# A change to a kernel

A Trainium2 kernel in raw Bass. Each change is traced through the code before it is run; then its result is given, and at the end why.

## The inputs

From the reference program:

~~~python
kernel_name = 'mk_seq_postln_d1_jaxref_r8_4a6538'
_drawn_inputs = setup_inputs
def setup_inputs(seed: int=0):
    np.random.seed(seed)
    _w = jnp.asarray
    def _L0_attn_setup():
        import jax, jax.numpy as jnp
        import numpy as np
        D_MODEL = 128
        NUM_HEADS = 16
        HEAD_DIM = D_MODEL // NUM_HEADS
        MAX_SEQ_LEN = 256
        def _rope_tables(seq_len, head_dim):
            inv_freq = 1.0 / 10000.0 ** (jnp.arange(0, head_dim, 2, dtype=jnp.float32) / head_dim)
            pos = jnp.arange(seq_len, dtype=jnp.float32)
            freqs = jnp.einsum('i,j->ij', pos, inv_freq)
            return (jnp.cos(freqs), jnp.sin(freqs))
        def _apply_rope(x, cos_half, sin_half):
            x_even = x[..., ::2]
            x_odd = x[..., 1::2]
            rot_even = x_even * cos_half - x_odd * sin_half
            rot_odd = x_even * sin_half + x_odd * cos_half
            return jnp.stack([rot_even, rot_odd], axis=-1).reshape(x.shape)
        key = jax.random.key(seed)
        ks = jax.random.split(key, 9)
        B, S = (2, 256)
        glorot = lambda k: jax.random.normal(k, (D_MODEL, D_MODEL), dtype=jnp.float32) * (1.0 / np.sqrt(D_MODEL))
        return {'x': jax.random.normal(ks[0], (B, S, D_MODEL), dtype=jnp.float32), 'wq': glorot(ks[1]), 'bq': jnp.zeros((D_MODEL,), jnp.float32), 'wk': glorot(ks[2]), 'bk': jnp.zeros((D_MODEL,), jnp.float32), 'wv': glorot(ks[3]), 'bv': jnp.zeros((D_MODEL,), jnp.float32), 'wo': glorot(ks[4]), 'bo': jnp.zeros((D_MODEL,), jnp.float32)}
    _L0_attn_in = _L0_attn_setup()
    def _L0_ffn_setup():
        import jax, jax.numpy as jnp
        import numpy as np
        H = 128
        E = 8
        B, S = (4, 256)
        key = jax.random.key(seed)
        k1, k2, k3, k4 = jax.random.split(key, 4)
        x = jax.random.normal(k1, (B, S, H), dtype=jnp.float32)
        wg = jax.random.normal(k2, (H, E), dtype=jnp.float32) * 0.02
        W = jax.random.normal(k3, (E, H, H), dtype=jnp.float32) * 0.02
        b = jax.random.normal(k4, (E, H), dtype=jnp.float32) * 0.02
        return {'x': x, 'wg': wg, 'W': W, 'b': b}
    _L0_ffn_in = _L0_ffn_setup()
    _d = {'L0_attn_x': _L0_attn_in['x'], 'L0_attn_wq': _L0_attn_in['wq'], 'L0_attn_bq': _L0_attn_in['bq'], 'L0_attn_wk': _L0_attn_in['wk'], 'L0_attn_bk': _L0_attn_in['bk'], 'L0_attn_wv': _L0_attn_in['wv'], 'L0_attn_bv': _L0_attn_in['bv'], 'L0_attn_wo': _L0_attn_in['wo'], 'L0_attn_bo': _L0_attn_in['bo'], 'L0_ffn_wg': _L0_ffn_in['wg'], 'L0_ffn_W': _L0_ffn_in['W'], 'L0_ffn_b': _L0_ffn_in['b']}
    _x0 = _d['L0_attn_x']
    _d['L0_attn_x'] = jax.random.normal(jax.random.fold_in(jax.random.key(seed), 1), (16, 256, 128), dtype=_x0.dtype)
    del _x0
    return _d
def setup_inputs(seed=0):
    import zlib
    import numpy as np
    out = dict(_drawn_inputs(seed))
    spreads = {'L0_attn_bq': (0.0, 0.456),
     'L0_attn_bk': (0.0, 0.573),
     'L0_attn_bv': (0.0, 0.1),
     'L0_attn_bo': (0.0, 0.1)}
    factors = {'L0_ffn_b': 8.0}
    for name, (base, spread) in spreads.items():
        noise = np.random.default_rng([zlib.crc32(name.encode()), seed]).standard_normal(out[name].shape)
        drawn = base * np.exp(spread * noise) if base else spread * noise
        out[name] = jnp.asarray(drawn.astype(out[name].dtype))
    for name, factor in factors.items():
        out[name] = (out[name] * factor).astype(out[name].dtype)
    return out
~~~

## The kernel

This version passes the check below. Parts that the changes do not touch are left out, as marked.

~~~python
import numpy as np
import concourse.bass as bass
from concourse import mybir
from contextlib import ExitStack
B, S, D = 16, 256, 128
H, HD = 16, 8
E = 8
TOK_TILES = S // 128
CAPACITY = B * S // E
GROUPS, GH = 4, 4
BLK = 32
NBLK = S // BLK
SCORE_ROWS = GH * 3 * HD
EPS = 1e-5
NEG = -3.0e9
BIG = float(2.0 ** 100)
SCALE = float(1.0 / np.sqrt(np.float32(HD)))
V_PITCH, V_ROW = 160, 640
V_WINDOW = [0, 96, 320, 416]
CHUNKS = [[(j, (2 * h, 2 * h + 1))] for j in range(4) for h in range(2)]
CHUNKS += [[(4, (0, 1, 2, 3))], [(5, (0, 1, 2, 3)), (7, (0, 1, 2, 3))], [(6, (0, 1, 2, 3))]]
NCH = len(CHUNKS)
A_SLOT, B_SLOT, PV_SLOT, SLOTS = 0, 2, 3, NCH + 3
CONSTS = {}
def _layout():
    at = 0
    for name, w in (("ident", 128), ("before", 128), ("cos", S), ("sin", S), ("mask_a", BLK), ("mask_b", BLK),
                    ("stacked", BLK), ("head_cols", 128), ("head_is", GH), ("tie", E), ("max_sel", H)):
        CONSTS[name] = (at, w)
        at += w
    return at
NCONST = _layout()
def width(j):
    return S - BLK * j
# ... lines 35 to 41 left out
def columns_of(chunk):
    return sum(width(j) * len(gs) for j, gs in chunk)
def layer_kernel(nc, x, wq, bq, wk, bk, wv, bv, wo, bo, wg, W, b, const, expert_rows, out):
    f32, fr, bf = mybir.dt.float32, mybir.dt.float32r, mybir.dt.bfloat16
    ALU, ACT, AX = mybir.AluOpType, mybir.ActivationFunctionType, mybir.AxisListType
    x_t = x.rearrange("b (n p) d -> b p n d", p=128)
    out_t = out.rearrange("b (n p) d -> b p n d", p=128)
    shape = [B, GROUPS, GH, 3, HD, S]
    q_parts, k_parts = (nc.dram_tensor(f"{n}_parts", shape, f32, kind="Internal").ap() for n in "qk")
    q_turned, k_turned = (nc.dram_tensor(f"{n}_turned", shape, f32, kind="Internal").ap() for n in "qk")
    with ExitStack() as ctx:
        def sb(name, shape, dt=f32):
            return ctx.enter_context(nc.sbuf_tensor(name, shape, dt))
# ... lines 55 to 59 left out
        def C(name, rows=slice(0, 128)):
            at, w = CONSTS[name]
            return cst[rows, at:at + w]
        w_in = sb("w_in", [128, 5, 128])
        w_hi, w_lo = sb("w_hi", [128, 5, 128], fr), sb("w_lo", [128, 5, 128], fr)
# ... lines 65 to 85 stand in the diff
        x_in = sb("x_in", [128, 2, 128])
        xt_hi = [sb(f"xt_hi{p}", [128, S], fr) for p in range(2)]
        xt_lo = [sb(f"xt_lo{p}", [128, S], fr) for p in range(2)]
        rot = sb("rot", [128, 2, S])
        rot_hi, rot_lo = sb("rot_hi", [128, 2, S], fr), sb("rot_lo", [128, 2, S], fr)
        turn_hi, turn_lo = sb("turn_hi", [128, 2, S], fr), sb("turn_lo", [128, 2, S], fr)
        v_rows = sb("v_rows", [128, 2, 128])
        q_diag = [sb(f"q_diag{p}", [128, GROUPS, GH, S], fr) for p in range(2)]
# ... lines 94 to 112 stand in the diff
        chosen, chosen_f = sb("chosen", [128, 2, E], bf), sb("chosen_f", [128, 2, E])
        seen = sb("seen", [128, E], bf)
        kept, n_kept, gate_kept = sb("kept", [128, 2, E]), sb("n_kept", [128, 2]), sb("gate_kept", [128, 2])
        route = sb("route", [128, S], fr)
        ps_a = [pb(f"ps_a{i}", [128, 512]) for i in range(2)]
        ps_b = [pb(f"ps_b{i}", [128, 512]) for i in range(2)]
# ... lines 119 to 125 stand in the diff
            xt_ready qk_ready v_ready a_ready b_ready pv_ready y_ready x1t_ready logits_ready loc_ready
# ... lines 127 to 133 stand in the diff
        s_ = {n: sem(n) for n in names}
        def after(eng, name, t, per=1, k=0):
            n = t * per + k
            if isinstance(n, int):
                n = min(n, B * per)
                if n <= 0:
                    return
            eng.wait_ge(s_[name], n)
        def of_seq(v, t):
            return v[t] if isinstance(t, int) else v[bass.ds(t, 1)].squeeze(0)
        def diag_block(t, g, j):
            return t[:, g, :, :].rearrange("p h x -> p (h x)")[:, j:GH * S:NBLK]
        def has(t):
            return not isinstance(t, int) or 0 <= t < B
        block = ctx.enter_context(nc.Block())
        def all_steps(eng, step):
            for s in range(-1, 3):
                step(s, s % 2, lambda o: (s + o) // 2)
            with eng.Fori(0, (B - 4) // 2) as u:
                for k in range(2):
# ... lines 154 to 160 stand in the diff
            w = s_["w_loaded"]
            for i, a in ((0, wq), (2, wk), (4, wv)):
# ... lines 163 to 178 stand in the diff
                if has(a):
                    after(sp, "xt_ready", a)
                    sp.dma_start(x_in[:, :, :], of_seq(x_t, a)).then_inc(s_["x_loaded"], 16)
                if has(d):
                    after(sp, "xb_done", d)
                    sp.dma_start(x_res[:, :, :], of_seq(x_t, d)).then_inc(s_["res_loaded"], 16)
                if has(b):
                    after(sp, "pv_ready", b - 2, NCH, NCH)
                    kp, qp = of_seq(k_turned, b), of_seq(q_parts, b)
                    sp.dma_start(q_plain[p][0:SCORE_ROWS, :, :].bitcast(f32), qp.rearrange("g h t d x -> (h t d) g x"))\
                        .then_inc(s_[f"bops_loaded{p}"], 16)
                    for hl in range(GH):
                        sp.dma_start(k_diag[p][24 * hl:24 * hl + 24, :, hl, :].bitcast(f32),
                                     kp[:, hl].rearrange("g t d x -> (t d) g x")).then_inc(s_[f"bops_loaded{p}"], 16)
                if has(e):
                    after(sp, "out_done", e, 1, 1)
                    sp.dma_start(of_seq(out_t, e), y_out[:, :, :]).then_inc(s_["stored"], 16)
                if has(a):
                    for src, name, dsts in ((rot_hi, "rothi_done", ((0, q_parts, 0), (0, q_parts, 2), (1, k_parts, 0), (1, k_parts, 1))),
# ... lines 198 to 200 left out
                        after(sp, name, a, 1, 1)
                        for qk, dst, tau in dsts:
                            sp.dma_start(of_seq(dst, a)[:, :, tau].rearrange("g h d x -> (g h) d x"),
                                         src[:, qk, :].bitcast(f32)).then_inc(s_["parts_written"], 16)
                    after(sp, "parts_written", a, 192, 192)
                    qp, kp = of_seq(q_turned, a), of_seq(k_parts, a)
                    after(sp, "a_ready", a - 2, NCH, NCH)
                    sp.dma_start(k_plain[q][0:SCORE_ROWS, :, :].bitcast(f32), kp.rearrange("g h t d x -> (h t d) g x"))\
                        .then_inc(s_[f"aops_loaded{q}"], 16)
                    for hl in range(GH):
                        sp.dma_start(q_diag[q][24 * hl:24 * hl + 24, :, hl, :].bitcast(f32),
                                     qp[:, hl].rearrange("g t d x -> (t d) g x")).then_inc(s_[f"aops_loaded{q}"], 16)
                if has(b):
                    after(sp, "maxrows_done", b, 1, 1)
                    sp.dma_start(q_plain[p][SCORE_ROWS:128, :, :].bitcast(f32),
                                 max_rows[:, :].bitcast(f32).unsqueeze(1).broadcast_to([32, GROUPS, S]))\
                        .then_inc(s_["maxrows_loaded"], 16)
            all_steps(sp, step)
            after(sp, "out_done", B - 1, 1, 1)
            sp.dma_start(of_seq(out_t, B - 1), y_out[:, :, :]).then_inc(s_["stored"], 16)
            sp.wait_ge(s_["stored"], 16 * B)
        @block.gpsimd
        def _(pool):
            def inverse_deviation(mv, rs, n, d):
                after(pool, f"mv{n}_done", d, 2, 2)
                pool.nop(nofuse=True)
                pool.tensor_scalar(rs[:, :], mv[:, :, 1], EPS, None, ALU.add).then_inc(s_[f"ve{n}_done"], 1)
# ... lines 228 to 234 stand in the diff
                pool.memset(k_diag[p][:, :, :, :].bitcast(f32), 0.0)
                pool.memset(k_plain[p][:, :, :].bitcast(f32), 0.0)
                pool.memset(q_plain[p][:, :, :].bitcast(f32), 0.0).then_inc(s_["ready_pool"], 1)
            pool.memset(seen[:, :], 0.0).then_inc(s_["ready_pool"], 1)
            def step(s, p, half):
                a, b, c, d = s + 1, s, s - 1, s - 2
                if has(d):
                    after(pool, "res_loaded", d, 16, 16)
                    after(pool, "z1_done", d)
                    pool.tensor_tensor(x_bias[:, :, :], x_res[:, :, :],
                                       out_bias[:, :].unsqueeze(1).broadcast_to([128, 2, 128]), ALU.add)\
                        .then_inc(s_["xb_done"], 1)
                    inverse_deviation(mv1, rs1, 1, d)
                if has(a):
                    after(pool, "roped", a, 1, 1)
                    pool.tensor_tensor(rot[:, :, :], rot_c[:, :, :], rot_s[:, :, :], ALU.add).then_inc(s_["rot_done"], 1)
# ... lines 251 to 255 left out
                    pool.tensor_tensor(rot_lo[:, :, :], rot[:, :, :], rot_hi[:, :, :].bitcast(f32), ALU.subtract)\
                        .then_inc(s_["rotlo_done"], 1)
                if has(b):
                    after(pool, "vrows_done", b, 1, 1)
                    after(pool, "pv_ready", b - 2, NCH, NCH)
# ... lines 261 to 265 left out
                    for jj in range(4):
                        for hl in range(GH):
                            dst = v_diag[p][BLK * hl:BLK * hl + BLK, jj:NBLK:4, :].rearrange("p t (g c) -> p t g c", c=V_PITCH)
                            src = v_rows[BLK * jj:BLK * jj + BLK, :, :].rearrange("p t (g c) -> p t g c", g=GROUPS)
                            last = pool.tensor_copy(dst[:, :, :, HD * hl:HD * hl + HD], src[:, :, :, HD * hl:HD * hl + HD])
                    last.then_inc(s_["v_done"], 1)
                    after(pool, "v_done", b, 1, 1)
                if has(d):
                    after(pool, "loc_ready", d, 1, 1)
                    for t in range(TOK_TILES):
                        pool.tensor_tensor(seen[:, :], seen[:, :], chosen[:, t, :], ALU.add).then_inc(s_["seen_done"], 1)
# ... lines 277 to 281 left out
        def _(act):
            act.wait_ge(s_["c_loaded"], 16)
            act.wait_ge(s_["ready_pool"], 3)
            for p in range(2):
                for g in range(GROUPS):
                    last = act.activation(
                        k_diag[p][SCORE_ROWS:128, g, :, :],
                        C("max_sel", slice(SCORE_ROWS, 128))[:, GH * g:GH * g + GH].unsqueeze(2).broadcast_to([32, GH, S]),
                        ACT.Copy)
                last.then_inc(s_["ready_act"], 1)
            def step(s, p, half):
                a, b, c, d = s + 1, s, s - 1, s - 2
                q = 1 - p
                for slot in range(SLOTS):
                    k = slot - B_SLOT
                    if has(c) and 0 <= k < NCH:
                        n = columns_of(CHUNKS[k])
                        after(act, "b_ready", c, NCH, k + 1)
                        after(act, "pv_ready", c, NCH, k + 1 - PR)
                        act.activation(probs[:, k % PR, 0:n], ps_b[k % 2][:, 0:n], ACT.Exp, scale=SCALE)\
                            .then_inc(s_["exp_done"], 1)
                    if slot == 2 and has(a):
                        after(act, "xt_ready", a, 1, 1)
                        after(act, "v_ready", a - 2, 1, 1)
                        act.activation(xt_hi[q][:, :], ps_m[:, 1, 0:S], ACT.Copy).then_inc(s_["xh_done"], 1)
                    if slot == 6 and has(d):
                        after(act, "x1t_ready", d, 1, 1)
                        act.activation(x1t_hi[:, :], ps_n[:, 0:S], ACT.Copy).then_inc(s_["x1h_done"], 1)
                    if slot == 8 and has(b):
                        after(act, "v_ready", b, 1, 1)
                        after(act, "v_done", b)
                        act.activation(v_rows[:, :, :], ps_m[:, 0, 0:256].rearrange("p (t c) -> p t c", t=2), ACT.Copy)\
                            .then_inc(s_["vrows_done"], 1)
                    if slot in (7, 9) and has(a):
                        src, dst, n, m = (rot_hi, turn_hi, "rothi_done", "turnhi_done") if slot == 7 else \
# ... lines 317 to 319 left out
                        act.activation(dst[:, :, :].rearrange("p i (r j) -> p i j r", j=NBLK),
                                       src[:, :, :].bitcast(f32).rearrange("p i (j r) -> p i j r", j=NBLK), ACT.Copy)\
                            .then_inc(s_[m], 1)
                    if slot == 9 and has(d):
                        after(act, "below_done", d, 1, 1)
                        act.activation(e_gate[:, :, :], below[:, :, :], ACT.Exp).then_inc(s_["egate_done"], 1)
# ... lines 326 to 340 stand in the diff
            dve.wait_ge(s_["c_loaded"], 16)
            for p in range(2):
# ... lines 343 to 354 stand in the diff
                    dve.tensor_scalar(dst[:, :, 0], src[:, :, 1], -1.0, None, ALU.mult)
# ... lines 356 to 369 stand in the diff
            dve.tensor_copy(bias_cols[:, :], ps_n[:, 0:5]).then_inc(s_["w_dve"], 1)
            dve.wait_ge(s_["w_dve"], 3)
            dve.tensor_copy(bv_wide[:, :], bias_cols[:, 4:5].broadcast_to([128, 128])).then_inc(s_["w_dve"], 1)
            dve.wait_ge(s_["w_ps_ready"], 2)
            dve.tensor_copy(we_hi[:, :, :], ps_m[:, :, :].rearrange("p a (e f) -> p (a e) f", e=4)).then_inc(s_["w_dve"], 1)
            dve.wait_ge(s_["w_dve"], 5)
            dve.tensor_tensor(we_lo[:, :, :], ps_m[:, :, :].rearrange("p a (e f) -> p (a e) f", e=4),
                              we_hi[:, :, :].bitcast(f32), ALU.subtract)
            dve.wait_ge(s_["w_ps_ready"], 3)
            dve.tensor_copy(out_bias[:, :], ps_n[:, 0:128]).then_inc(s_["w_dve"], 1)
            def norm_stats(z, st, mv, n, d):
                for t in range(2):
                    dve.bn_stats(st[:, t, :], z[:, t, :]).then_inc(s_[f"st{n}_done"], 1)
                for t in range(2):
# ... lines 384 to 389 stand in the diff
                for t in range(2):
                    last = dve.tensor_scalar(y_out[:, t, :], z2[:, t, :], mv2[:, t, 0:1], rs2[:, t:t + 1],
                                             ALU.subtract, ALU.mult)
                last.then_inc(s_["out_done"], 1)
            def step(s, p, half):
                a, b, c, d, e = s + 1, s, s - 1, s - 2, s - 3
                q = 1 - p
                for slot in range(SLOTS):
                    k = slot - A_SLOT
                    if has(b) and 0 <= k < NCH:
                        after(dve, "a_ready", b, NCH, k + 1)
# ... lines 401 to 403 left out
                        for j, gs in CHUNKS[k]:
                            n = len(gs) * width(j)
                            last = dve.tensor_reduce(row_max[:, NBLK - 1 - j, gs[0]:gs[-1] + 1],
                                                     ps_a[k % 2][:, col:col + n].rearrange("p (g x) -> p g x", g=len(gs)),
# ... lines 408 to 413 stand in the diff
                        after(dve, "xh_done", a, 1, 1)
                        dve.tensor_tensor(xt_lo[q][:, :], ps_m[:, 1, 0:S], xt_hi[q][:, :].bitcast(f32), ALU.subtract)\
                            .then_inc(s_["xl_done"], 1)
                    if slot == 2 and has(d):
                        after(dve, "y_ready", d, 1, 1)
                        after(dve, "xb_done", d, 1, 1)
                        dve.tensor_tensor(z1[:, :, :], ps_m[:, 0, 0:2 * 128].rearrange("p (t f) -> p t f", t=2),
                                          x_bias[:, :, :], ALU.add).then_inc(s_["z1_done"], 1)
                        after(dve, "z1_done", d, 1, 1)
                        norm_stats(z1, st1, mv1, 1, d)
                    if slot == 3 and has(d):
                        after(dve, "rs1_done", d, 1, 1)
                        for t in range(2):
                            dve.tensor_scalar(x1[:, t, :], z1[:, t, :], mv1[:, t, 0:1], rs1[:, t:t + 1],
                                              ALU.subtract, ALU.mult).then_inc(s_["x1_done"], 1)
                    if slot == 4 and has(a):
                        after(dve, "qk_ready", a, 1, 1)
                        after(dve, "rot_done", a)
                        for i in range(2):
                            dve.scalar_tensor_tensor(out=rot_c[:, i, :], in0=ps_m[:, 0, S * i:S * i + S],
                                                     scalar=bias_cols[:, 2 * i:2 * i + 1], in1=C("cos"),
                                                     op0=ALU.add, op1=ALU.mult)
                            last = dve.scalar_tensor_tensor(out=rot_s[:, i, :], in0=ps_m[:, 1, S * i:S * i + S],
                                                            scalar=bias_cols[:, 2 * i + 1:2 * i + 2], in1=C("sin"),
                                                            op0=ALU.add, op1=ALU.mult)
                        last.then_inc(s_["roped"], 1)
                    if slot == 6 and has(d):
                        after(dve, "x1h_done", d, 1, 1)
                        dve.tensor_tensor(x1t_lo[:, :], ps_n[:, 0:S], x1t_hi[:, :].bitcast(f32), ALU.subtract)\
# ... lines 443 to 451 stand in the diff
                                                 in1=C("tie").unsqueeze(1).broadcast_to([128, 2, E]),
                                                 op0=ALU.is_ge, op1=ALU.mult).then_inc(s_["rank_done"], 1)
                        after(dve, "rank_done", d, 1, 1)
                        dve.tensor_reduce(first[:, :], rank[:, :, :], AX.X, ALU.max).then_inc(s_["first_done"], 1)
                        after(dve, "first_done", d, 1, 1)
                        after(dve, "seen_done", d, 2)
                        dve.tensor_tensor(chosen[:, :, :], rank[:, :, :], first[:, :].unsqueeze(2).broadcast_to([128, 2, E]),
                                          ALU.is_equal)
                        dve.tensor_tensor(chosen_f[:, :, :], rank[:, :, :], first[:, :].unsqueeze(2).broadcast_to([128, 2, E]),
                                          ALU.is_equal).then_inc(s_["chosen_done"], 1)
                    if slot == 10 and has(d):
                        after(dve, "egate_done", d, 1, 1)
                        dve.tensor_reduce(e_sum[:, :], e_gate[:, :, :], AX.X, ALU.add).then_inc(s_["gate_sum"], 1)
                        after(dve, "gate_sum", d, 1, 1)
                        dve.reciprocal(gate[:, :], e_sum[:, :]).then_inc(s_["gate_done"], 1)
                        after(dve, "loc_ready", d, 1, 1)
                        dve.tensor_scalar(route[0:E, :], ps_route, -1.0, BIG, ALU.add, ALU.mult)
                        dve.scalar_tensor_tensor(out=kept[:, :, :], in0=ps_loc, scalar=float(CAPACITY),
                                                 in1=chosen_f[:, :, :], op0=ALU.is_lt, op1=ALU.mult)\
                            .then_inc(s_["route_done"], 1)
                        after(dve, "route_done", d, 1, 1)
                        dve.tensor_reduce(n_kept[:, :], kept[:, :, :], AX.X, ALU.add).then_inc(s_["nkept_done"], 1)
                        after(dve, "nkept_done", d, 1, 1)
                        dve.tensor_tensor(gate_kept[:, :], n_kept[:, :], gate[:, :], ALU.mult).then_inc(s_["gk_done"], 1)
                    if slot == 11 and has(b):
                        after(dve, "a_taken", b, NCH, NCH)
                        dve.tensor_tensor(max_wide[:, :, :].rearrange("p i (g h) -> p (i g) h", g=GROUPS),
                                          row_max[:, :, :].rearrange("p i g -> p (i g)").unsqueeze(2).broadcast_to([128, NBLK * GROUPS, GH]),
                                          C("head_is").unsqueeze(1).broadcast_to([128, NBLK * GROUPS, GH]), ALU.mult)\
                            .then_inc(s_["widened"], 1)
                        after(dve, "widened", b, 1, 1)
                        dve.tensor_copy(max_parts[:, :, 0:H], max_wide[:, :, :]).then_inc(s_["parted"], 1)
# ... lines 484 to 497 stand in the diff
                        dve.tensor_reduce(y_sel[:, t, :], ps_m[:, :, :].rearrange("p a (e f) -> p f (a e)", e=4),
                                          AX.X, ALU.max).then_inc(s_["moe_taken"], 1)
                        after(dve, "moe_taken", d, 2, t + 1)
                        after(dve, "gk_done", d, 1, 1)
                        dve.scalar_tensor_tensor(out=z2[:, t, :], in0=y_sel[:, t, :], scalar=gate_kept[:, t:t + 1],
                                                 in1=x1[:, t, :], op0=ALU.mult, op1=ALU.add).then_inc(s_["z2_done"], 1)
# ... lines 504 to 509 left out
        def _(pe):
            pe.wait_ge(s_["w_dve"], 2)
            for i in range(5):
                mm = pe.matmul(ps_n[:, i:i + 1], bias_rows[0:1, i, :], one[0:1, 0:1], start=(i == 0), stop=True, skip_group_check=True)
            mm.then_inc(s_["w_ps_ready"], 1)
            for e in range(E):
# ... lines 516 to 527 stand in the diff
                pe.matmul(out, sh, ml, start=False, stop=False, skip_group_check=True)
                return pe.matmul(out, sl, mh, start=False, stop=stop, skip_group_check=True)
            def masks(dst, chunk, rows, at_end):
                col = 0
                for j, gs in chunk:
# ... lines 533 to 539 stand in the diff
            def step(s, p, half):
                a, b, c, d = s + 1, s, s - 1, s - 2
                q = 1 - p
                for slot in range(SLOTS):
                    k = slot - B_SLOT
                    if has(c) and 0 <= k < NCH:
                        if k == 0:
                            after(pe, f"bops_loaded{q}", half(-1), 80, 80)
                            after(pe, "maxrows_loaded", c, 16, 16)
                        after(pe, "exp_done", c, NCH, k - 1)
# ... lines 550 to 556 stand in the diff
                            after(pe, f"aops_loaded{p}", half(0), 80, 80)
                        after(pe, "a_taken", b, NCH, k - 1)
# ... lines 559 to 565 stand in the diff
                        if k == 0:
                            after(pe, "v_done", c, 1, 1)
                            after(pe, "normed", c, 2)
                        for j, g, col in parts_of(CHUNKS[k]):
                            mm = pe.matmul(ps_pv[:, g // 2, BLK * j:S], v_diag[q][:, j, V_WINDOW[g]:V_WINDOW[g] + 128],
                                           probs[:, k % PR, col:col + width(j)], start=(j == 0 and g == 0),
                                           stop=(k == NCH - 1), skip_group_check=True)
                        mm.then_inc(s_["pv_ready"], 1)
                    if slot == 2 and has(a):
                        after(pe, "x_loaded", a, 16, 16)
                        after(pe, "moe_taken", d - 1, 2, 2)
                        after(pe, "vrows_done", b - 1, 1, 1)
                        for t in range(2):
                            mm = pe.transpose(ps_m[:, 1, 128 * t:128 * t + 128], x_in[:, t, :], C("ident"))
                        mm.then_inc(s_["xt_ready"], 1)
                    if slot == 2 and has(d):
# ... lines 582 to 590 stand in the diff
                        if has(d):
                            after(pe, "z1_done", d, 1, 1)
                        for i in range(2):
                            for o in range(2):
                                mm = three(ps_m[:, o, S * i:S * i + S], (w_hi[:, 2 * i + o, :], w_lo[:, 2 * i + o, :]),
                                           (xt_hi[q][:, :], xt_lo[q][:, :]), i == 0, i == 1)
                        mm.then_inc(s_["qk_ready"], 1)
                    if slot == 5 and has(d):
                        after(pe, "x1_done", d, 2, 2)
                        after(pe, "maxrows_done", b)
                        for t in range(2):
                            mm = pe.transpose(ps_n[:, 128 * t:128 * t + 128], x1[:, t, :], C("ident"))
                        mm.then_inc(s_["x1t_ready"], 1)
                    if slot == 6 and has(b):
# ... lines 605 to 608 left out
                        for t in range(2):
                            tok = slice(128 * t, 128 * t + 128)
                            mm = three(ps_m[:, 0, tok], (xt_hi[p][:, tok], xt_lo[p][:, tok]),
                                       (w_hi[:, 4, :], w_lo[:, 4, :]), t == 0, t == 1)
                        mm.then_inc(s_["v_ready"], 1)
# ... lines 614 to 622 stand in the diff
                        after(pe, "seen_done", d, 2)
                        for t in range(2):
                            terms = [(before_bf, chosen[:, t, :]), (ones_bf, seen[:, :])] + [(ones_bf, chosen[:, 0, :])] * t
                            for i, (l, r) in enumerate(terms):
                                pe.matmul(ps_loc[:, t, :], l[:, :], r, start=(t == 0 and i == 0), stop=(i == len(terms) - 1),
                                          skip_group_check=True)
                        for t in range(2):
                            mm = pe.transpose(ps_route[:, 128 * t:128 * t + 128], chosen_f[:, t, :], C("ident"))
                        mm.then_inc(s_["loc_ready"], 1)
                    if slot == 12 and has(b):
# ... lines 633 to 640 stand in the diff
                        t = (slot - 11) // 2
                        if t == 0:
                            if has(b):
                                after(pe, "vrows_done", b, 1, 1)
                        else:
                            after(pe, "moe_taken", d, 2, 1)
                        for h in range(2):
                            o = ps_m[:, h, :].rearrange("p (e f) -> p e f", e=4)
                            tok = slice(128 * t, 128 * t + 128)
                            three(o, (x1t_hi[:, tok], x1t_lo[:, tok]), (we_hi[:, 4 * h:4 * h + 4, :], we_lo[:, 4 * h:4 * h + 4, :]),
# ... lines 651 to 653 left out
                            mm = pe.matmul(ps_m[:, h, :], route[:, tok], route_rows[:, 512 * h:512 * h + 512],
                                           start=False, stop=True, skip_group_check=True)
                        mm.then_inc(s_["moe_ready"], 1)
            all_steps(pe, step)
def constants():
    c = np.zeros((128, NCONST), np.float32)
    def put(name, v, rows=slice(0, 128)):
        at, w = CONSTS[name]
        c[rows, at:at + w] = v
    p = np.arange(128)
    put("ident", np.eye(128))
    put("before", (p[:, None] < p[None, :]))
    inv_freq = (np.float32(1) / np.float32(10000) ** (np.arange(0, HD, 2, dtype=np.float32) / np.float32(HD))).astype(np.float32)
    freqs = (np.arange(S, dtype=np.float32)[None, :] * inv_freq[:, None]).astype(np.float32)
    rows = (p % HD) // 2
    put("cos", np.cos(freqs[rows].astype(np.float64)))
    put("sin", np.sin(freqs[rows].astype(np.float64)))
    r, col = p % BLK, np.arange(BLK)
    put("mask_a", np.where(col[None, :] > r[:, None], NEG, 0.0))
    put("mask_b", np.where(col[None, :] < r[:, None], NEG, 0.0))
    put("stacked", r[:, None] == col[None, :])
    put("head_cols", (p[:, None] // BLK) == ((p[None, :] // HD) % GH))
    put("head_is", (p[:, None] // BLK) == np.arange(GH)[None, :])
    put("tie", (E - np.arange(E))[None, :])
    put("max_sel", -((np.arange(32)[:, None] % H) == np.arange(H)[None, :]).astype(np.float32), slice(SCORE_ROWS, 128))
    sel = np.repeat(np.eye(E, dtype=np.float32), 128, axis=1)
# ... lines 680 to 682 left out
def kernel(**inputs):
# ... lines 684 to 696 left out
    args.append(nc.dram_tensor("out_0_dram", (B, S, D), _mybir.dt.float32, kind="ExternalOutput").ap())
# ... lines 698 to 700 left out
~~~

## The check

Each version is built for the chip and then run in the instruction-level simulator with its race detector on. The run must end, and the outputs must be finite and agree with the reference within bounds. A version can fail by a data race, a semaphore race, a deadlock, NaN or inf, wrong values, a read of memory that it has not written, or a refusal by the build. The simulator fills memory that was never written with NaN and refuses most reads of bytes that still belong to an earlier tile. The race detector takes semaphore waits and drains, with what follows from them, as order. Queue order serves between TensorE's matmuls and transposes, except in the row-tile case below; on another engine it does not order a compute instruction's write after an earlier compute instruction's read, whatever the distance. It also counts as data races, when nothing orders them, two engines on one PSUM bank and 32-partition quadrant, reads included; two matmuls from different row tiles of one tiling mode into one bank and quadrant; and two Pool instructions in which different Q7 cores both read or both write the same 16 partitions, the cores being counted from each operand's start partition. A wait on an engine's compute instruction covers its earlier compute instructions. Most reads of SBUF or PSUM bytes last written under another tensor's name are refused, padding included.

## Change 1, to the kernel above

~~~diff
--- before.py
+++ after.py
@@ -65,21 +65,20 @@
         bias_rows = sb("bias_rows", [1, 6, 128])
         bias_cols = sb("bias_cols", [128, 5])
         bv_wide = sb("bv_wide", [128, 128])
-        wo_plain = sb("wo_plain", [128, 128])
-        wo_rows = sb("wo_rows", [128, 2, 128])
+        wo_in = sb("wo_in", [128, 128])
         out_bias = sb("out_bias", [128, 128])
         PR = 3
         probs = sb("probs", [128, PR, 512])
         w_exp = probs[:, 0:2, :].rearrange("p a (e f) -> p (a e) f", f=128)
         we_hi, we_lo = sb("we_hi", [128, E, 128], fr), sb("we_lo", [128, E, 128], fr)
         wg_in = sb("wg_in", [128, E])
-        wg_hi, wg_lo = sb("wg_hi", [128, E], fr), sb("wg_lo", [128, E], fr)
+        wg_parts = sb("wg_parts", [128, 2, E], fr)
         rot_cs = sb("rot_cs", [128, 2, 2, S])
         rot_c, rot_s = rot_cs[:, 0], rot_cs[:, 1]
         rows_in = rot_cs[:, :, :, :].rearrange("p a b x -> p (a b x)")
         b_row = sb("b_row", [1, E * 128])
         route_rows = sb("route_rows", [128, E * 128], fr)
-        ident_r, mask_a_r, mask_b_r = sb("ident_r", [128, 128], fr), sb("mask_a_r", [128, BLK], fr), sb("mask_b_r", [128, BLK], fr)
+        ident_bf, mask_a_bf, mask_b_bf = sb("ident_bf", [128, 128], bf), sb("mask_a_bf", [128, BLK], bf), sb("mask_b_bf", [128, BLK], bf)
         stacked_r = sb("stacked_r", [128, BLK], fr)
         before_bf, ones_bf = sb("before_bf", [128, 128], bf), sb("ones_bf", [128, 128], bf)
         one, minus_half = sb("one", [1, 128]), sb("minus_half", [128, 2])
@@ -94,19 +93,20 @@
         k_plain = [sb(f"k_plain{p}", [128, GROUPS, S], fr) for p in range(2)]
         row_max = sb("row_max", [128, NBLK, GROUPS])
         max_wide = sb("max_wide", [128, NBLK, H])
-        max_parts = sb("max_parts", [128, NBLK, 128], fr)
+        max_parts = sb("max_parts", [128, NBLK, 2 * H], fr)
         max_rows = sb("max_rows", [32, S], fr)
         v_diag = [sb(f"v_diag{p}", [128, NBLK, V_ROW]) for p in range(2)]
         k_diag = [sb(f"k_diag{p}", [128, GROUPS, GH, S], fr) for p in range(2)]
         q_plain = [sb(f"q_plain{p}", [128, GROUPS, S], fr) for p in range(2)]
         inv_den = sb("inv_den", [128, 2, S])
-        attn = sb("attn", [128, 2, S])
+        attn = sb("attn", [128, S])
         x_res, x_bias = sb("x_res", [128, 2, 128]), sb("x_bias", [128, 2, 128])
         z1, x1, z2 = sb("z1", [128, 2, 128]), sb("x1", [128, 2, 128]), sb("z2", [128, 2, 128])
         y_sel, y_out = sb("y_sel", [128, 2, 128]), sb("y_out", [128, 2, 128])
         st1, mv1, rs1 = sb("st1", [128, 2, 6]), sb("mv1", [128, 2, 2]), sb("rs1", [128, 2])
         st2, mv2, rs2 = sb("st2", [128, 2, 6]), sb("mv2", [128, 2, 2]), sb("rs2", [128, 2])
         x1t_hi, x1t_lo = sb("x1t_hi", [128, S], fr), sb("x1t_lo", [128, S], fr)
+        logits = sb("logits", [128, 2, E])
         top, below, e_gate = sb("top", [128, 2]), sb("below", [128, 2, E]), sb("e_gate", [128, 2, E])
         e_sum, gate = sb("e_sum", [128, 2]), sb("gate", [128, 2])
         rank, first = sb("rank", [128, 2, E]), sb("first", [128, 2])
@@ -119,7 +119,7 @@
         ps_pv = pb("ps_pv", [128, 2, S])
         ps_m = pb("ps_m", [128, 2, 512])
         ps_n = pb("ps_n", [128, 512])
-        ps_log = ps_n[:, 0:2 * E].rearrange("p (t e) -> p t e", t=2)
+        ps_log = ps_n[:, 0:4 * E].rearrange("p (t w e) -> p t w e", t=2, w=2)
         ps_loc = ps_n[:, 32:32 + 2 * E].rearrange("p (t e) -> p t e", t=2)
         ps_route = ps_n[0:E, 64:64 + S]
         names = """w_loaded c_loaded x_loaded res_loaded parts_written aops_loaded0 aops_loaded1 bops_loaded0 bops_loaded1 maxrows_loaded stored
@@ -127,7 +127,7 @@
             ex_ready moe_ready w_ps_ready
             xh_done exp_done x1h_done egate_done maxrows_done
             a_taken xl_done roped v_done max_done widened parted den_done normed z1_done st1_done mv1_done rs1_done
-            x1_done x1l_done top_done below_done gate_sum gate_done rank_done first_done chosen_done kept_done nkept_done
+            x1_done x1l_done logits_done top_done below_done gate_sum gate_done rank_done first_done chosen_done kept_done nkept_done
             gk_done route_done moe_taken z2_done st2_done mv2_done rs2_done out_done
             ve1_done ve2_done turnhi_done turnlo_done vrows_done rot_done rothi_done rotlo_done xb_done chosenbf_done seen_done
             ready_dve ready_pool ready_act swapped split_hi w_dve""".split()
@@ -154,7 +154,7 @@
                     step(u * 2 + (3 + k), (3 + k) % 2, lambda o: u + (3 + k + o) // 2)
             for s in range(B - 1, B + 2):
                 step(s, s % 2, lambda o: (s + o) // 2)
-        N_WEIGHT_DMAS = 7 + 5 + 4 + 4
+        N_WEIGHT_DMAS = 12
         @block.sync
         def _(sp):
             sp.dma_start(cst[:, :], const).then_inc(s_["c_loaded"], 16)
@@ -163,16 +163,12 @@
                 sp.dma_start(w_in[:, i, :], a).then_inc(w, 16)
             for i, a in ((0, bq), (2, bk), (4, bv), (5, bo)):
                 sp.dma_start(bias_rows[:, i, :], a.rearrange("(o n) -> o n", o=1)).then_inc(w, 16)
-            sp.dma_start(wo_plain[:, :], wo).then_inc(w, 16)
+            sp.dma_start(wo_in[:, :], wo).then_inc(w, 16)
             sp.dma_start(wg_in[:, :], wg).then_inc(w, 16)
             sp.dma_start(w_exp[:, :, :], W.rearrange("e f h -> f e h")).then_inc(w, 16)
             sp.dma_start(b_row[:, :], b.rearrange("(o e) f -> o (e f)", o=1)).then_inc(w, 16)
             sp.wait_ge(s_["ready_pool"], 1)
             sp.dma_start(rows_in[0:E, :], expert_rows).then_inc(w, 16)
-            for gp in range(2):
-                for par in range(2):
-                    g = 2 * gp + par
-                    sp.dma_start(wo_rows[64 * par:64 * par + 32, gp, :], wo[32 * g:32 * g + 32, :]).then_inc(w, 16)
             def step(s, p, half):
                 a, b, c, d, e = s + 1, s, s - 1, s - 2, s - 3
                 q = 1 - p
@@ -228,7 +224,6 @@
                 after(pool, f"ve{n}_done", d, 1, 1)
                 pool.tensor_tensor(rs[:, :], rs[:, :], minus_half[:, :], ALU.pow).then_inc(s_[f"rs{n}_done"], 1)
             pool.memset(minus_half[:, :], -0.5)
-            pool.memset(wo_rows[:, :, :], 0.0)
             pool.memset(rows_in[:, :], 0.0).then_inc(s_["ready_pool"], 1)
             for p in range(2):
                 pool.memset(q_diag[p][:, :, :, :].bitcast(f32), 0.0)
@@ -326,15 +321,16 @@
                 if has(b):
                     after(act, "ex_ready", b, 1, 1)
                     after(act, "maxrows_loaded", b, 16)
-                    act.activation(max_rows[:, :], ps_n[0:32, 0:S], ACT.Copy).then_inc(s_["maxrows_done"], 1)
+                    for i in range(4):
+                        last = act.activation(max_rows[:, :].rearrange("m (i2 i r) -> m i i2 r", i2=2, i=4)[:, i],
+                                              ps_n[32 * i:32 * i + 32, 0:2 * BLK].rearrange("m (i2 r) -> m i2 r", i2=2), ACT.Copy)
+                    last.then_inc(s_["maxrows_done"], 1)
             all_steps(act, step)
         @block.vector
         def _(dve):
             dve.memset(one[:, :], 1.0)
             dve.memset(ones_bf[:, :], 1.0)
-            dve.memset(attn[:, :, :], 0.0)
             dve.memset(route[:, :].bitcast(f32), 1.0)
-            dve.memset(max_parts[:, :, :].bitcast(f32), 0.0)
             for p in range(2):
                 dve.memset(v_diag[p][:, :, :], 0.0).then_inc(s_["ready_dve"], 1)
             dve.wait_ge(s_["ready_dve"], 2)
@@ -343,12 +339,12 @@
                 for g in range(GROUPS):
                     dve.tensor_copy(v_diag[p][:, :, V_PITCH * g + 32:V_PITCH * g + 64],
                                     C("head_cols")[:, 0:32].unsqueeze(1).broadcast_to([128, NBLK, 32]))
-            dve.tensor_copy(ident_r[:, :], C("ident"))
-            dve.tensor_copy(mask_a_r[:, :], C("mask_a"))
-            dve.tensor_copy(mask_b_r[:, :], C("mask_b"))
+            dve.tensor_copy(ident_bf[:, :], C("ident"))
+            dve.tensor_copy(mask_a_bf[:, :], C("mask_a"))
+            dve.tensor_copy(mask_b_bf[:, :], C("mask_b"))
             dve.tensor_copy(stacked_r[:, :], C("stacked"))
             dve.tensor_copy(before_bf[:, :], C("before")).then_inc(s_["w_dve"], 1)
-            dve.wait_ge(s_["w_loaded"], 16 * 16)
+            dve.wait_ge(s_["w_loaded"], 16 * N_WEIGHT_DMAS)
             for i in (0, 2):
                 for t, rows in ((w_in, 128), (bias_rows, 1)):
                     src, dst = (t[0:rows, i + o, :].rearrange("p (m two) -> p m two", two=2) for o in (0, 1))
@@ -356,14 +352,14 @@
                     last = dve.tensor_copy(dst[:, :, 1], src[:, :, 0])
             last.then_inc(s_["swapped"], 1)
             dve.wait_ge(s_["swapped"], 1)
-            for hi, full in ((w_hi, w_in), (wg_hi, wg_in)):
-                dve.tensor_copy(hi.ap(), full.ap())
+            dve.tensor_copy(w_hi[:, :, :], w_in[:, :, :])
+            dve.tensor_copy(wg_parts[:, 0, :], wg_in[:, :])
             dve.tensor_copy(route_rows[:, :], rows_in[:, :]).then_inc(s_["split_hi"], 1)
             dve.wait_ge(s_["split_hi"], 1)
             dve.tensor_copy(route_rows[32:33, :], b_row[:, :]).then_inc(s_["split_hi"], 1)
             dve.wait_ge(s_["split_hi"], 2)
             dve.tensor_tensor(route_rows[64:65, :], b_row[:, :], route_rows[32:33, :].bitcast(f32), ALU.subtract)
-            dve.tensor_tensor(wg_lo[:, :], wg_in[:, :], wg_hi[:, :].bitcast(f32), ALU.subtract)
+            dve.tensor_tensor(wg_parts[:, 1, :], wg_in[:, :], wg_parts[:, 0, :].bitcast(f32), ALU.subtract)
             dve.tensor_tensor(w_lo[:, :, :], w_in[:, :, :], w_hi[:, :, :].bitcast(f32), ALU.subtract)\
                 .then_inc(s_["w_dve"], 1)
             dve.wait_ge(s_["w_ps_ready"], 1)
@@ -384,6 +380,18 @@
                     after(dve, f"st{n}_done", d, 2, t + 1)
                     dve.nop(nofuse=True)
                     dve.bn_aggr(mv[:, t, :], st[:, t, :]).then_inc(s_[f"mv{n}_done"], 1)
+            def normalise(c, t):
+                if t == 0:
+                    after(dve, "pv_ready", c, NCH, NCH)
+                    after(dve, "y_ready", c)
+                tok = slice(128 * t, 128 * t + 128)
+                dve.reciprocal(inv_den[:, :, tok], ps_pv[:, :, tok]).then_inc(s_["den_done"], 1)
+                after(dve, "den_done", c, 2, t + 1)
+                for g in range(GROUPS):
+                    gp, at = g // 2, 64 * (g % 2)
+                    last = dve.tensor_tensor(attn[32 * g:32 * g + 32, tok], ps_pv[at:at + 32, gp, tok],
+                                             inv_den[at + 32:at + 64, gp, tok], ALU.mult)
+                last.then_inc(s_["normed"], 1)
             def output(e):
                 after(dve, "rs2_done", e, 1, 1)
                 after(dve, "stored", e, 16)
@@ -408,6 +416,8 @@
                                                      AX.X, ALU.max)
                             col += n
                         last.then_inc(s_["a_taken"], 1)
+                    if slot in (0, 1) and has(d):
+                        normalise(d, slot)
                     if slot == 1 and has(e):
                         output(e)
                     if slot == 2 and has(a):
@@ -443,9 +453,12 @@
                             .then_inc(s_["x1l_done"], 1)
                     if slot == 8 and has(d):
                         after(dve, "logits_ready", d, 1, 1)
-                        dve.tensor_reduce(top[:, :], ps_log, AX.X, ALU.max).then_inc(s_["top_done"], 1)
+                        dve.tensor_reduce(logits[:, :, :], ps_log.rearrange("p t w e -> p t e w"), AX.X, ALU.add)\
+                            .then_inc(s_["logits_done"], 1)
+                        after(dve, "logits_done", d, 1, 1)
+                        dve.tensor_reduce(top[:, :], logits[:, :, :], AX.X, ALU.max).then_inc(s_["top_done"], 1)
                         after(dve, "top_done", d, 1, 1)
-                        dve.tensor_tensor(below[:, :, :], ps_log, top[:, :].unsqueeze(2).broadcast_to([128, 2, E]),
+                        dve.tensor_tensor(below[:, :, :], logits[:, :, :], top[:, :].unsqueeze(2).broadcast_to([128, 2, E]),
                                           ALU.subtract).then_inc(s_["below_done"], 1)
                         after(dve, "below_done", d, 1, 1)
                         dve.scalar_tensor_tensor(out=rank[:, :, :], in0=below[:, :, :], scalar=0.0,
@@ -484,14 +497,6 @@
                         after(dve, "parted", b, 2, 1)
                         dve.tensor_tensor(max_parts[:, :, H:2 * H], max_wide[:, :, :], max_parts[:, :, 0:H].bitcast(f32),
                                           ALU.subtract).then_inc(s_["parted"], 1)
-                    if slot == 13 and has(c):
-                        after(dve, "pv_ready", c, NCH, NCH)
-                        after(dve, "y_ready", c)
-                        dve.reciprocal(inv_den[:, :, :], ps_pv[:, :, :]).then_inc(s_["den_done"], 1)
-                        after(dve, "den_done", c, 1, 1)
-                        for par in range(2):
-                            dve.tensor_tensor(attn[64 * par:64 * par + 32, :, :], ps_pv[64 * par:64 * par + 32, :, :],
-                                              inv_den[64 * par + 32:64 * par + 64, :, :], ALU.mult).then_inc(s_["normed"], 1)
                     if slot in (12, 13) and has(d):
                         t = slot - 12
                         after(dve, "moe_ready", d, 2, t + 1)
@@ -516,12 +521,12 @@
                 mm = pe.transpose(ps_m[:, e // 4, 128 * (e % 4):128 * (e % 4) + 128], w_exp[:, e, :], C("ident"))
             mm.then_inc(s_["w_ps_ready"], 1)
             pe.wait_ge(s_["w_dve"], 4)
-            pe.matmul(ps_n[:, 0:128], bv_wide[:, :], wo_plain[:, :], start=True, stop=False)
+            pe.matmul(ps_n[:, 0:128], bv_wide[:, :], wo_in[:, :], start=True, stop=False)
             pe.matmul(ps_n[:, 0:128], one[0:1, :], bias_rows[0:1, 5, :], start=False, stop=True).then_inc(s_["w_ps_ready"], 1)
             pe.wait_ge(s_["w_dve"], 6)
             pe.wait_ge(s_["ready_pool"], 4)
             pe.wait_ge(s_["ready_act"], 2)
-            pe.wait_ge(s_["w_loaded"], 16 * 16)
+            pe.wait_ge(s_["w_loaded"], 16 * N_WEIGHT_DMAS)
             def three(out, st, mv, start, stop):
                 (sh, sl), (mh, ml) = st, mv
                 pe.matmul(out, sh, mh, start=start, stop=False, skip_group_check=True)
@@ -533,7 +538,7 @@
                     n = len(gs) * width(j)
                     v = dst[:, col:col + n].rearrange("p (g x) -> p g x", g=len(gs))
                     v = v[:, :, width(j) - BLK:width(j)] if at_end else v[:, :, 0:BLK]
-                    mm = pe.matmul(v, ident_r[:, :], rows[:, :].unsqueeze(1).broadcast_to([128, len(gs), BLK]),
+                    mm = pe.matmul(v, ident_bf[:, :], rows[:, :].unsqueeze(1).broadcast_to([128, len(gs), BLK]),
                                    start=False, stop=True, skip_group_check=True)
                     col += n
                 return mm
@@ -550,7 +555,7 @@
                         for i, (j, g, col) in enumerate(parts_of(CHUNKS[k])):
                             pe.matmul(ps_b[k % 2][:, col:col + width(j)], diag_block(k_diag[q], g, j),
                                       q_plain[q][:, g, BLK * j:S], start=(i == 0), stop=False, skip_group_check=True)
-                        masks(ps_b[k % 2], CHUNKS[k], mask_b_r, False).then_inc(s_["b_ready"], 1)
+                        masks(ps_b[k % 2], CHUNKS[k], mask_b_bf, False).then_inc(s_["b_ready"], 1)
                     k = slot - A_SLOT
                     if has(b) and 0 <= k < NCH:
                         if k == 0:
@@ -559,7 +564,7 @@
                         for i, (j, g, col) in enumerate(parts_of(CHUNKS[k])):
                             pe.matmul(ps_a[k % 2][:, col:col + width(j)], diag_block(q_diag[p], g, NBLK - 1 - j),
                                       k_plain[p][:, g, 0:width(j)], start=(i == 0), stop=False, skip_group_check=True)
-                        masks(ps_a[k % 2], CHUNKS[k], mask_a_r, True).then_inc(s_["a_ready"], 1)
+                        masks(ps_a[k % 2], CHUNKS[k], mask_a_bf, True).then_inc(s_["a_ready"], 1)
                     k = slot - PV_SLOT
                     if has(c) and 0 <= k < NCH:
                         after(pe, "exp_done", c, NCH, k + 1)
@@ -582,9 +587,8 @@
                         after(pe, "moe_taken", d - 1, 2, 2)
                         after(pe, "normed", d, 2, 2)
                         for t in range(2):
-                            for gp in range(2):
-                                mm = pe.matmul(ps_m[:, 0, 128 * t:128 * t + 128], attn[:, gp, 128 * t:128 * t + 128],
-                                               wo_rows[:, gp, :], start=(t == 0 and gp == 0), stop=(gp == 1), skip_group_check=True)
+                            mm = pe.matmul(ps_m[:, 0, 128 * t:128 * t + 128], attn[:, 128 * t:128 * t + 128], wo_in[:, :],
+                                           start=(t == 0), stop=True, skip_group_check=True)
                         mm.then_inc(s_["y_ready"], 1)
                     if slot == 4 and has(a):
                         after(pe, "xl_done", a, 1, 1)
@@ -614,9 +618,9 @@
                     if slot == 7 and has(d):
                         after(pe, "x1l_done", d, 1, 1)
                         for t in range(2):
-                            for i, (xa, wb) in enumerate(((x1t_hi, wg_hi), (x1t_hi, wg_lo), (x1t_lo, wg_hi), (x1t_lo, wg_lo))):
-                                mm = pe.matmul(ps_log[:, t, :], xa[:, 128 * t:128 * t + 128], wb[:, :],
-                                               start=(t == 0 and i == 0), stop=(i == 3), skip_group_check=True)
+                            for i, xa in enumerate((x1t_hi, x1t_lo)):
+                                mm = pe.matmul(ps_log[:, t], xa[:, 128 * t:128 * t + 128], wg_parts[:, :, :],
+                                               start=(t == 0 and i == 0), stop=(i == 1), skip_group_check=True)
                         mm.then_inc(s_["logits_ready"], 1)
                     if slot == 9 and has(d):
                         after(pe, "chosen_done", d, 1, 1)
@@ -633,8 +637,9 @@
                         after(pe, "parted", b, 2, 2)
                         if has(d):
                             after(pe, "route_done", d, 1, 1)
-                        for i in range(NBLK):
-                            mm = pe.matmul(ps_n[:, BLK * i:BLK * i + BLK], max_parts[:, i, :], stacked_r[:, :],
+                        for i in range(NBLK // 4):
+                            mm = pe.matmul(ps_n[:, BLK * i:BLK * i + BLK],
+                                           max_parts[:, 4 * i:4 * i + 4, :].rearrange("p i m -> p (i m)"), stacked_r[:, :],
                                            start=(i == 0), stop=True, skip_group_check=True)
                         mm.then_inc(s_["ex_ready"], 1)
                     if slot in (11, 13) and has(d):
~~~

### Trace

1. Hunks in order.
- Tensors: `wo_plain`/`wo_rows` become `wo_in`; `wg_hi`/`wg_lo` become `wg_parts [128,2,8]`; identity and masks become bf16; `max_parts` shrinks to `[128,8,32]`; `attn` becomes `[128,256]`; `logits [128,2,8]` is new.
- PSUM: `ps_log` widens to columns 0:32 of `ps_n`.
- Semaphores: `logits_done` is added; `N_WEIGHT_DMAS = 12`.
- SP: four `wo_rows` DMAs go. Pool: the `wo_rows` memset goes.
- ACT: `max_rows` comes from four quadrant copies.
- DVE set-up: memsets of `attn` and `max_parts` go; bf16 casts; `wg_parts` split; w_loaded wait is changed.
- DVE loop: `normalise(d, slot)` in slots 0 and 1 replaces the slot 13 block; logits get a reduce.
- PE: `wo_in` projection, bf16 masks, two logits matmuls per t, two ex matmuls instead of eight.

2. DMA count. Increments of `w_loaded`: `w_in` 3, `bias_rows` 4, then wo, wg, W, b 4, then `rows_in` 1. The sum is 12, so the target is 192. Before it was 16 DMAs and 256; the old constant 20 was not used by the printed waits. All twelve must land before DVE goes on. PE reads `wo_in` after `pe.wait_ge(s_["w_dve"], 4)`, which DVE reaches only past that wait. The count is closed.

3. Pool set-up. `pool.memset(rows_in[:, :], 0.0).then_inc(ready_pool)` still comes first, two more increments follow in the p loop, and `seen` gives the fourth. SP waits for 1, ACT for 3, PE for 4. No number depended on the `wo_rows` memset.

4. Are all bytes written that the removed memsets used to cover? `max_parts` has 2H = 32 columns: `0:H` is written by the copy, `H:2H` by the subtraction, over all 8 blocks and 128 partitions. `attn` rows 32g..32g+31 for g = 0..3 give all 128 rows, and two `tok` halves give 256 columns. Nothing is left for a read of NaN.

5. wg split. `wg_parts[:, 0, :]` is written before the `split_hi` increments; the subtraction into `wg_parts[:, 1, :]` follows `dve.wait_ge(s_["split_hi"], 2)`. The next instruction increments `w_dve`, and PE waits for 6. Read after write is ordered on both sides.

6. bf16 masks. Both operands of the mask matmul are bf16, so dtypes agree. Ones and zeros are exact, and -3e9 stays about -3e9 in bf16, which still drives exp to 0 and loses every maximum. The output is fp32 in the same bank with `start=False`, so it adds where the fp32r score matmuls set the bits. The casts precede the `before_bf` increment of `w_dve`. Legal and harmless.

7. Max rows indices. For i=0 the stationary is blocks 0..3, columns (i' m), so output partition 32i'+m and columns 0:32 hold block i'. For i=1, columns 32:64 hold block 4+i'. ACT with i=3 reads partitions 96:128, columns 0:64 as (i2 r), and writes column (4*i2+3)*32+r, blocks 3 and 7. This equals the old `BLK*i` layout. Operands are 32 partitions starting at quadrant boundaries, and both shapes are [32,2,32]. Only the last copy increments `maxrows_done`, and a wait on it covers the earlier three. Write after the DMA read: `after(act, "maxrows_loaded", b, 16)` stands before all four.

8. Could PE overwrite `ps_n` while ACT still reads? Slot 5 waits `maxrows_done` for b, meaning all sequences below b. In the early step s=1 without d, slot 12 writes again; before it PE slot 2 waited `maxrows_loaded` for c=0, which SP issues only after `maxrows_done`. The removed `max_parts` zeros have no remaining reader. `max_parts` overwritten by DVE at b: its `a_ready` wait comes from PE instructions behind the previous ex matmuls, and matmuls complete in order according to the Trainium skill's TensorE page. Ordered.

9. Logits. `ps_log[:, t]` is 16 columns, t=0 at 0:16 and t=1 at 16:32; `ps_loc` begins at 32. The first matmul (t=0, i=0) starts and clears the bank's bits; t=1 then finds them clear and overwrites at i=0, adds at i=1, as the Trainium skill's PSUM page states. Each w column sums (hi+lo)·w_part, and the reduce over innermost w adds both parts: the same four products, differing only in fp32 rounding. `logits` is read by `top` and `below`, which `top_done` and `below_done` close before the next sequence. PE overwrites the bank in slot 9 after `chosen_done`, later than the PSUM reduce.

10. Projection mapping. Old: group g=2gp+par sat at rows 64par of plane gp and met `wo[32g:32g+32]`. New: `gp, at = g // 2, 64 * (g % 2)` reads numerators at `at`, denominators at `at+32`, and writes attn row 32g against `wo_in` row 32g. For g=3: plane 1, rows 64:96 and 96:128, output 96:128. One PSUM and one SBUF input, so the two-SBUF-quadrant hazard and the two-PSUM-input fault do not arise.

11. Does the move to the next step deadlock? Sequence 0 has PV in step 1, slots 3..13 (NCH=11). In step 2, DVE slot 0 waits pv_ready 11; PE's step 1 slot 13 needs exp_done, and no d work exists yet. In a middle step s=7, d=5: pv_ready 66 comes from PE step 6, which needs only DVE slots up to 13 of step 6. PE slot 2 waits normed 2*5+2=12, DVE gives 11 and 12 in slots 0 and 1, whose `a_ready` needs are PE slots 0 and 1. PE slot 3 with c=6 waits normed 12, already met. Last: step 17, d=15, waits pv_ready 176 and gives normed 32; y_ready becomes 16. No cycle.

12. Write-after-read in `normalise`. `inv_den` and `attn` for sequence d were last read by DVE multiplies and PE's y matmuls of d-1. `after(dve, "y_ready", c)` needs d, and PE reached that only after normed 2d, so both reads are finished. t=1's reciprocal comes behind the same wait. `den_done` is 2 per sequence, waits 2d+1 and 2d+2. `ps_pv` is overwritten only behind normed 2c, so no bank collision with DVE.

13. Waits that left with the slot 13 block: pv_ready c, y_ready c, den_done. Did the den_done self-wait order something after it? The slot 13 writes are `y_sel[:,1]` and `z2[:,1]`. Between the previous `y_sel` reader and its rewrite DVE passes self-waits such as `after(dve, "z1_done", d, 1, 1)`; `z2[:,1]` follows the `moe_taken` self-wait. In step 1, `row_max` is rewritten in slot 0 after `widened` was waited. `max_wide` is rewritten after a later `a_ready`, behind PE's parted 2 wait. None used the removed wait alone.

14. Space falls: `max_parts` by 3 KiB, `attn` by 1 KiB, `wo_rows` by 1 KiB. The left-out lines touch no removed name as far as the printed uses show.

15. Weighing. No fault was met. The riskiest new access is DVE's read of `ps_pv` and rewrite of `attn` in the following step; `after(pe, "normed", c, 2)` before PV and the `y_ready` wait in `normalise` close it. The forecast is a pass, with a small remainder for races over unprinted lines.

Verdict before the run: it passes the check (chance of passing: 88 in 100).

### Result

The version passed the check.

## Why change 1 passed

A near version failed with a data race:

~~~text
PsumBankConflict: PSUM bank conflict (core 0): DVE READ(ps_pv) and the earlier PE WRITE(ps_pv) both use PSUM bank 4, partitions 0-31, and nothing orders them: the earlier instruction is PE instruction #218 and engine DVE is only synchronized with PE instructions through #204.
Prior Instruction I-2304 :  PE Matmult out=[dt.float32@ps_pv_set+384:[[512, 128], [1, 128]]] in=[dt.float32@probs_set+1408:[[1536, 128], [1, 128]], dt.float32@v_diag0_set+2976:[[5120, 128], [1, 128]]] start_tensor_calc=False stop_tensor_calc=False tile_size=(128, 128) tile_position=(0, 0)  update:S[pv_ready]++1
[cut]
~~~

From that version to this one:

~~~diff
--- before.py
+++ after.py
@@ -21,5 +21,4 @@
 CHUNKS += [[(4, (0, 1, 2, 3))], [(5, (0, 1, 2, 3)), (7, (0, 1, 2, 3))], [(6, (0, 1, 2, 3))]]
 NCH = len(CHUNKS)
-TILE_DONE = [1 + max(k for k, c in enumerate(CHUNKS) if any(j < n for j, _ in c)) for n in (NBLK // 2, NBLK)]
 A_SLOT, B_SLOT, PV_SLOT, SLOTS = 0, 2, 3, NCH + 3
 CONSTS = {}
@@ -383,6 +382,6 @@
                     dve.bn_aggr(mv[:, t, :], st[:, t, :]).then_inc(s_[f"mv{n}_done"], 1)
             def normalise(c, t):
-                after(dve, "pv_ready", c, NCH, TILE_DONE[t])
                 if t == 0:
+                    after(dve, "pv_ready", c, NCH, NCH)
                     after(dve, "y_ready", c)
                 tok = slice(128 * t, 128 * t + 128)
@@ -418,6 +417,6 @@
                             col += n
                         last.then_inc(s_["a_taken"], 1)
-                    if slot == 0 and has(d):
-                        normalise(d, 1)
+                    if slot in (0, 1) and has(d):
+                        normalise(d, slot)
                     if slot == 1 and has(e):
                         output(e)
@@ -499,6 +498,4 @@
                         dve.tensor_tensor(max_parts[:, :, H:2 * H], max_wide[:, :, :], max_parts[:, :, 0:H].bitcast(f32),
                                           ALU.subtract).then_inc(s_["parted"], 1)
-                    if slot == 11 and has(c):
-                        normalise(c, 0)
                     if slot in (12, 13) and has(d):
                         t = slot - 12
~~~

The easiest place to break is DVE's read of `ps_pv`. Each plane is 256 fp32 columns, so both planes share one 2 KiB bank. `normalise` reads only columns 0:128 for t=0, but PE still writes columns 128 and up in that bank for j of 4 or more.

The line that holds is `after(dve, "pv_ready", c, NCH, NCH)`: all 11 chunks are done before either half is read.

The near version waited for `TILE_DONE[0]`, which is 8 (chunks 0 to 7 hold j 0 to 3), and called `normalise(c, 0)` in slot 11. Its message names PE writing `ps_pv` at offset 384, 128 wide: plane 1, column 128. The `v_diag0` offset 2976 is 4·640+416, so j=4, g=3, the last matmul of chunk 8. The DVE read is likely the t=0 reciprocal; the message does not name the instruction. Disjoint columns do not help. The check and the PSUM page of the Trainium skill both count bank and quadrant, reads included.

The next overwrite is held off by `after(pe, "normed", c, 2)`, met only after both halves are normalised.

On a chip. No chip run of this version is shown, and a pass in the simulator leaves that open.

The trace in hindsight. The forecast was right. Steps 11 and 12 decided it together. Step 11 counts pv_ready 66 for d=5 (5·11+11), but only as a deadlock test. Step 12 rests the bank argument on `normed`, which guards the next sequence's overwrite. Step 15 names `normed` and `y_ready` and leaves out the full `pv_ready` wait, the line that the near version weakened.

Recounted: 12 DMAs, normed 12 and 32, pv_ready 176, `max_parts` down 3 KiB.

The pass settles, for the simulator, the doubts over zeros no longer written, the removed waits and the four quadrant copies. Step 14's claim about removed names rested on left-out lines.

To carry over. When a PSUM result is consumed in column halves, check that the wait covers every matmul still writing any column of that bank and quadrant, not only those writing the half being read.
